# A change to a kernel

A Trainium2 kernel in Tile. Each change is traced through the code before it is run; then its result is given, and at the end why.

## The inputs

From the reference program:

~~~python
kernel_name = 'mk_prb_d2_jaxref_r4_28a8d3'
~~~

The reference program's inputs, by name, type and shape:

~~~text
L0_attn_hidden_states: float32 [4, 512, 512]
L0_attn_position_ids: int32 [4, 512]
L0_attn_q_w: float32 [512, 512]
L0_attn_k_w: float32 [512, 512]
L0_attn_v_w: float32 [512, 512]
L0_attn_o_w: float32 [512, 512]
L0_attn_W1: float32 [32, 16, 16]
L0_attn_b1: float32 [32, 1, 16]
L0_attn_ttt_norm_weight: float32 [32, 16]
L0_attn_ttt_norm_bias: float32 [32, 16]
L0_attn_ttt_lr_weight: float32 [32, 1, 512]
L0_attn_ttt_lr_bias: float32 [32, 1]
L0_attn_learnable_token_idx: float32 [16]
L0_attn_post_norm_weight: float32 [512]
L0_attn_post_norm_bias: float32 [512]
L0_ffn_gate_w: float32 [1408, 512]
L0_ffn_up_w: float32 [1408, 512]
L0_ffn_down_w: float32 [512, 1408]
L0_ffn_gate_s: float32 [1408]
L0_ffn_up_s: float32 [1408]
L0_ffn_down_s: float32 [512]
L1_attn_W_DKV: float32 [512, 128]
L1_attn_b_DKV: float32 [128]
L1_attn_W_UK: float32 [128, 2048]
L1_attn_b_UK: float32 [2048]
L1_attn_W_UV: float32 [128, 2048]
L1_attn_b_UV: float32 [2048]
L1_attn_W_DQ: float32 [512, 384]
L1_attn_b_DQ: float32 [384]
L1_attn_W_UQ: float32 [384, 2048]
L1_attn_b_UQ: float32 [2048]
L1_attn_W_QR: float32 [128, 64]
L1_attn_W_KR: float32 [128, 64]
L1_attn_W_O: float32 [2048, 512]
L1_attn_b_O: float32 [512]
L1_ffn_gate_up_proj: float32 [4, 512, 1024]
L1_ffn_down_proj: float32 [4, 512, 512]
~~~

## The kernel

This version passes the check below. Parts that the changes do not touch are left out, as marked.

~~~python
import math
from contextlib import ExitStack
from itertools import chain
import numpy as np
import concourse.bass as bass
import concourse.tile as tile
from concourse import mybir
from concourse.masks import make_identity
from concourse._compat import with_exitstack
F32 = mybir.dt.float32
AF = mybir.ActivationFunctionType
ALU = mybir.AluOpType
AX = mybir.AxisListType
PSUM = bass.MemoryType.PSUM
P = 128
B, L, HS = 4, 512, 512
NT = B * L
NC = HS // P
NH, HD, K = 32, 16, 16
NM = L // K
NG = 16
W2 = NG * HD
CH = 4
CT = CH * K
NCHUNK = NM // CH
CW = B * CT
# ... lines 27 to 34 stand in the diff
NI = INTER // P
H, D, KVC, QC, RD = 16, 128, 128, 384, 64
HALF = RD // 2
THETA = 10000.0
NHG = 4
HPG = H // NHG
KQ = P - HALF
E, EI = 4, 512
@with_exitstack
def trunk_kernel(ctx: ExitStack, tc: tile.TileContext, a: dict, out: bass.AP):
    nc = tc.nc
    const = ctx.enter_context(tc.tile_pool(name="const", bufs=1))
    def load(pool, name, shape, src=None, eng=None):
        t = pool.tile(shape, F32, tag=name, name=name)
        (eng or nc.sync).dma_start(out=t, in_=a[name] if src is None else src)
        return t
    ident = const.tile([P, P], F32, tag="ident", name="ident")
    make_identity(nc, ident)
    eps_ln = const.tile([P, 1], F32, tag="eps_ln", name="eps_ln")
    nc.vector.memset(eps_ln, LN_EPS)
    dram = ctx.enter_context(tc.tile_pool(name="dram", bufs=1, space=bass.MemoryType.DRAM))
    yd = dram.tile([B, L, HS], F32, tag="yd", name="yd")
    xe_d = dram.tile([2 * NCHUNK, P, NC, E, 32], F32, tag="xe_d", name="xe_d")
    lat_d = dram.tile([1 + QC // P, P, B, NCHUNK, CT], F32, tag="lat_d", name="lat_d")
    bo = const.tile([P, HS], F32, tag="bo", name="bo")
# ... lines 60 to 63 left out
    with ExitStack() as px:
        one = px.enter_context(tc.tile_pool(name="b_one", bufs=1))
        wk = px.enter_context(tc.tile_pool(name="b_wk", bufs=2))
        ps_pj = px.enter_context(tc.tile_pool(name="b_pspj", bufs=2, space=PSUM))
        ps_ff = px.enter_context(tc.tile_pool(name="b_psff", bufs=2, space=PSUM))
        ps_dn = px.enter_context(tc.tile_pool(name="b_psdn", bufs=1, space=PSUM))
        ps_st = px.enter_context(tc.tile_pool(name="b_psst", bufs=1, space=PSUM))
        quarters = [slice(32 * q, 32 * q + 32) for q in range(4)]
        def mm(out, lhsT, rhs, start=True, stop=True):
            nc.tensor.matmul(out, lhsT=lhsT, rhs=rhs, start=start, stop=stop, skip_group_check=True)
        def psum():
            return ps_pj.tile([P, 512], F32, tag="pj", name="pj")
        xTs, xns = {}, {}
        def load_rows(t, src, ch, u):
            for b2 in range(2):
                nc.sync.dma_start(
                    out=t[b2 * CT : (b2 + 1) * CT, :], in_=src[2 * u + b2, ch * CT : (ch + 1) * CT, :]
                )
        def row_norm(dst, src, nm):
            st = wk.tile([P, 6], F32, tag="ln_st", name=f"ln_st{nm}")
            mv = wk.tile([P, 2], F32, tag="ln_mv", name=f"ln_mv{nm}")
            nc.vector.bn_stats(out=st, in_=src)
            nc.vector.bn_aggr(out=mv, in_=st)
            rs = wk.tile([P, 1], F32, tag="ln_rs", name=f"ln_rs{nm}")
            nc.scalar.activation(rs, mv[:, 1:2], AF.Sqrt, bias=eps_ln, scale=1.0)
            nc.vector.reciprocal(rs, rs)
            nc.vector.tensor_scalar(dst, src, mv[:, 0:1], rs, ALU.subtract, ALU.mult)
        def transposed(src):
            pt = psum().rearrange("p (c t) -> p c t", c=NC)
            for c in range(NC):
                nc.tensor.transpose(pt[:, c, :], src[:, c * P : (c + 1) * P], ident)
            return pt
        def norm_rows(ch):
            for u in range(2):
                xt = wk.tile([P, HS], F32, tag="xt", name=f"xt{ch}_{u}", bufs=4)
                load_rows(xt, a["x"], ch, u)
                row_norm(xt, xt, f"{ch}_{u}")
                xns[ch, u] = xt
        def norm_turn(ch):
            xTs[ch] = wk.tile([P, NC, CW], F32, tag="xT", name=f"xT{ch}", bufs=3)
            for u in range(2):
                nc.scalar.copy(xTs[ch][:, :, u * P : (u + 1) * P], transposed(xns.pop((ch, u))))
                yield 0.6
        norm_rows(0)
        wk_w = load(one, "wk", [P, NC, HS], a["wk"].rearrange("(c p) o -> p c o", p=P))
        wvl = one.tile([P, NC, HS + NS * 4], F32, tag="wv", name="wvl")
        wv_w = wvl[:, :, :HS]
# ... lines 111 to 113 left out
        row = {nm: wk.tile([P, HS], F32, tag="yf", name=f"row_{nm}", bufs=4)[:1] for nm in ("gamma", "beta", "dsc", "small")}
        rows_small = row["small"][:, : P + K]
        for name in ("gamma", "beta"):
            nc.scalar.dma_start(
                out=row[name].rearrange("o (be al x) -> o be al x", be=NC, al=4),
                in_=by_head(name).rearrange("al be h d -> be al (h d)").unsqueeze(0),
            )
        nc.scalar.dma_start(out=rows_small[:, :P], in_=a["lrb"].rearrange("p o -> o p"))
        nc.scalar.dma_start(out=rows_small[:, P:], in_=a["tok"].unsqueeze(0))
        bones = load(one, "bones", [P, P], eng=nc.scalar)
        m2 = load(one, "m2", [P, 2], eng=nc.scalar)
        gamma_row = wk.tile([P, HS], F32, tag="xr", name="gamma_row")
        gbeta_row = one.tile([P, HS], F32, tag="gbeta_row", name="gbeta_row")
        lrw = load(one, "lrw", [P, NC, P], a["lrw"].rearrange("(c p) m -> p c m", p=P))
        wq_w = load(one, "wq", [P, NC, HS], a["wq"].rearrange("(c p) o -> p c o", p=P))
        one_row = one.tile([1, P], F32, tag="one_row", name="one_row")
        nc.vector.memset(one_row, 1.0)
        def spread_row(dst, src):
            pr = psum()[:, : src.shape[-1]]
            mm(pr, one_row, src)
# ... lines 134 to 141 left out
        for h in range(2):
            r = slice(4 * h, 4 * h + 4)
# ... lines 144 to 146 left out
            for j, name in enumerate(("gamma", "b1")):
                nc.gpsimd.dma_start(out=tok8[r, j], in_=by_head(name)[:, :, h].rearrange("al be d -> be al d"))
        w0 = one.tile([P, NC, HD], F32, tag="w0", name="w0")
        for al in range(4):
            for h in range(2):
                src = a["W1"].rearrange("p (be bp h d) -> p be bp h d", be=4, bp=2, h=2)
                p0 = 32 * al + 16 * h
                nc.gpsimd.dma_start(out=w0[p0 : p0 + 16], in_=src[32 * al : 32 * al + 16, :, 0, h, :])
# ... lines 155 to 159 left out
        nc.vector.tensor_mul(wv_w, wv_w, gamma_row.unsqueeze(1).to_broadcast([P, NC, HS]))
        nc.vector.tensor_copy(
            wvl[:, :, HS:].rearrange("p c (s al) -> p c s al", s=NS),
# ... lines 163 to 166 left out
        for _ in norm_turn(0):
            pass
        rows_d = [dram.tile([CH, NS, K, B, RW], F32, tag=f"rows{ch}", name=f"rows{ch}") for ch in range(NCHUNK)]
        z_d = [dram.tile([NC * P, B, CT], F32, tag=f"z{ch}", name=f"z{ch}") for ch in range(NCHUNK)]
        k1, q1, rows = {}, {}, {}
        def features(ch, w, got, tag, bufs):
            t = got[ch] = wk.tile([P, NC, CW], F32, tag=tag, name=f"{tag}_{ch}", bufs=bufs)
            for be in range(NC):
                pp = psum()[:, :CW]
                for c in range(NC):
                    mm(pp, w[:, c, be * P : (be + 1) * P], xTs[ch][:, c, :], c == 0, c == NC - 1)
                nc.scalar.copy(t[:, be, :], pp)
                yield 1.72
# ... lines 180 to 183 left out
        def token_tile(ch, u):
            t = wk.tile([P, NS, RW], F32, tag="rows", name=f"rows_{ch}_{u}")
            view = t.rearrange("p (be h) x -> p be h x", h=2)
            tcols = slice(u * P, (u + 1) * P)
            def split(ap):
                return ap.rearrange("p (be al h d) -> p be al h d", be=NC, al=4, h=2)
            pk = psum()
            for be in range(NC):
                nc.tensor.transpose(pk[:, be * P : (be + 1) * P], k1[ch][:, be, tcols], ident)
            for h in range(2):
                nc.scalar.copy(
                    view[:, :, h, 0:64].rearrange("p be (al d) -> p be al d", d=HD), split(pk)[:, :, :, h, :]
                )
            yield 0.6
            half = HS // 2
            for e2, cols in enumerate((slice(0, half), slice(half, HS + NS * 4))):
                n = cols.stop - cols.start
                pv = psum()[:, :n]
                for c in range(NC):
                    mm(pv, xTs[ch][:, c, tcols], wvl[:, c, cols], c == 0, c == NC - 1)
                part = slice(2 * e2, 2 * e2 + 2)
                for h in range(2):
                    nc.vector.tensor_add(
                        view[:, part, h, 64:128].rearrange("p be (al d) -> p be al d", d=HD),
                        pv[:, :half].rearrange("p (be al h d) -> p be al h d", be=2, al=4, h=2)[:, :, :, h, :],
                        split(gbeta_row)[:, part, :, h, :],
                    )
                yield n / 149
            pl = pv[:, half:].rearrange("p (s al) -> p s al", s=NS)
# ... lines 213 to 220 left out
            yield 0.0
        def spread(ap):
            return ap.unsqueeze(2).to_broadcast([P, NG, HD])
        def prepare(n):
# ... lines 225 to 230 left out
            for h in range(2):
                nc.gpsimd.tensor_scalar_mul(sk[:, :, :, h, :], at(k1[ch], slice(0, P)), m2[:, h : h + 1])
            for al, r in enumerate(quarters):
# ... lines 234 to 241 left out
            return dict(
                sk=sk.rearrange("p b be h t -> p (b be) (h t)"), km=km.rearrange("p b al h d -> p (b al) (h d)"), kv=kv
            )
        def weights_out(n):
            flat = wacc.rearrange("p b be d -> p (b be) d")
            for al, r in enumerate(quarters):
                (nc.vector.tensor_copy if al < 2 else nc.scalar.copy)(wq_bd[r, :, al, :HD], flat[r])
# ... lines 249 to 252 left out
        def first_product(n, pre):
            pz = ps_st.tile([P, NG, 2 * HD], F32, tag="pz", name=f"pz_{n}")
            mm(pz[:, :, :HD], bones, gsum.rearrange("p b al d -> p (b al) d"), True, False)
            for b in range(B):
                for be, r in enumerate(quarters):
                    mm(
# ... lines 259 to 265 left out
        def gradient(n, pz, pre):
            z = pz[:, :, :HD]
            s = wk.tile([P, NG], F32, tag="s", name=f"s_{n}")
            nc.vector.tensor_reduce(s, z, AX.X, ALU.add)
            xh = wk.tile([P, NG, HD], F32, tag="xh", name=f"xh_{n}", bufs=1)
            nc.vector.scalar_tensor_tensor(xh, spread(s), -1.0 / HD, z, ALU.mult, ALU.add)
# ... lines 272 to 274 left out
            nc.vector.tensor_reduce(v, sq, AX.X, ALU.add)
            r = wk.tile([P, NG], F32, tag="r", name=f"r_{n}")
            nc.scalar.activation(r, v, AF.Sqrt, bias=eps_ttt, scale=1.0 / HD)
# ... lines 278 to 284 left out
            nc.vector.tensor_mul(
                by_batch(pair[:, 0]),
                by_batch(xh),
                g2.rearrange("p al d -> p (al d)").unsqueeze(1).to_broadcast([P, B, 4 * HD]),
# ... lines 289 to 292 left out
            nc.vector.tensor_reduce(
                s12.rearrange("p k g -> p (k g)"), pair.rearrange("p k g d -> p (k g) d"), AX.X, ALU.add
            )
            u = wk.tile([P, NG, HD], F32, tag="u", name=f"u_{n}", bufs=1)
            nc.vector.scalar_tensor_tensor(u, spread(s12[:, 0, :]), -1.0 / HD, pair[:, 0], ALU.mult, ALU.add)
            nc.vector.tensor_mul(xh, xh, spread(s12[:, 1, :]))
            nc.vector.scalar_tensor_tensor(u, xh, -1.0 / HD, u, ALU.mult, ALU.add)
# ... lines 300 to 302 left out
        def update(n, g, pre):
            for be, r in enumerate(quarters):
                (nc.vector.tensor_copy if be < 2 else nc.scalar.copy)(g_bd[r, :, be, :], g[r])
            for b in range(B):
                for al, r in enumerate(quarters):
                    mm(
# ... lines 309 to 315 left out
            nc.vector.scalar_tensor_tensor(flat, g, ntok, flat, ALU.mult, ALU.add)
        zch, zbs = {}, {}
        def queries_out(n, wh):
            po = ps_st.tile([P, NC, 4, K + 1], F32, tag="pso", name=f"pso_{n}")
            for b, r in enumerate(quarters):
                for be in range(NC):
                    mm(po[r, be, :, :K], wh[:, 4 * b + be, :], wq_bd[:, 4 * b + be, :, HD:], be == 0, False)
            return po
        def out_operands(n, g, pz):
# ... lines 325 to 327 left out
            for be, r in enumerate(quarters):
                nc.vector.scalar_tensor_tensor(
# ... lines 330 to 332 left out
                    mneg[r].unsqueeze(1).to_broadcast([32, NG, K]),
                    ALU.add,
                    ALU.mult,
                )
            return gh
        def emit_out(n, po, gh):
            ch, i = divmod(n, CH)
            for al in range(4):
                for b, r in enumerate(quarters):
                    mm(
# ... lines 343 to 353 left out
            if i == CH - 1:
                dst = z_d[ch].rearrange("(x hd) b t -> hd x b t", hd=32)
                for b, r in enumerate(quarters):
# ... lines 357 to 361 left out
        dsc = one.tile([P, HS], F32, tag="dsc", name="dsc")
        nc.gpsimd.dma_start(out=row["dsc"], in_=a["dsc"].unsqueeze(0))
        hid, yf = {}, {}
        def gate_up(ch, i):
            if i == 0:
                hid[ch] = wk.tile([P, NI, CW], F32, tag="hid", name=f"hid_{ch}", bufs=1)
            pf = ps_ff.tile([P, 2, CW], F32, tag="pf", name=f"pf_{ch}_{i}")
            for j, nm in enumerate(("wg", "wu")):
                w = wk.tile([P, NC, P], F32, tag=nm, name=f"{nm}_{ch}_{i}")
                nc.sync.dma_start(out=w, in_=a[nm][i])
                for c in range(NC):
                    mm(pf[:, j, :], w[:, c, :], xTs[ch][:, c, :], c == 0, c == NC - 1)
            sg = wk.tile([P, CW], F32, tag="sg", name=f"sg_{ch}_{i}")
            nc.scalar.activation(sg, pf[:, 0, :], AF.Silu, scale=gs[:, i : i + 1])
            nc.vector.scalar_tensor_tensor(
                hid[ch][:, i, :], pf[:, 1, :], us[:, i : i + 1], sg, ALU.mult, ALU.mult
            )
            yield 3.43
        def down(ch, u):
            xr = wk.tile([P, HS], F32, tag="xr", name=f"xr_{ch}_{u}")
            load_rows(xr, a["x"], ch, u)
            pd = ps_dn.tile([P, HS], F32, tag="pd", name=f"pd_{ch}_{u}")
            for i in range(NI):
                w = wk.tile([P, HS], F32, tag="wd", name=f"wd_{ch}_{u}_{i}", bufs=4)
                nc.sync.dma_start(out=w, in_=a["wd"][i * P : (i + 1) * P, :])
                mm(pd, hid[ch][:, i, u * P : (u + 1) * P], w, i == 0, i == NI - 1)
                if i in (3, 7):
                    yield 3.43
            t = wk.tile([P, HS], F32, tag="yf", name=f"yf_{ch}_{u}", bufs=4)
# ... lines 391 to 394 left out
            yield 2.57
        ch8 = one.tile([NS, 4, 32], F32, tag="ch8", name="ch8")
        for j, name in enumerate(("gamma", "beta")):
# ... lines 398 to 404 left out
        wo = one.tile([P, NC, HS], F32, tag="wo", name="wo")
        onesd = one.tile([P, P], F32, tag="onesd", name="onesd")
        nc.vector.memset(onesd, 1.0 / HS)
        brow = one.tile([P, HS], F32, tag="brow", name="brow")
        def finish_constants():
            nc.sync.dma_start(out=wo, in_=a["wo"].rearrange("(c p) o -> p c o", p=P))
            spread_row(dsc, row["dsc"])
            pt = psum()[:, :NS]
            nc.tensor.transpose(pt, ch8.rearrange("s al x -> s (al x)"), ident[:NS, :NS])
            nc.vector.tensor_copy(by_ch, pt)
            yield 1.0
            pr = psum()
            for c in range(NC):
                pnb_b = wk.tile([P, P], F32, tag="pnb_b", name=f"pnb_b{c}")
                nc.vector.tensor_copy(pnb_b, pnb[:, c : c + 1].to_broadcast([P, P]))
                mm(pr, pnb_b, wo[:, c, :], c == 0, c == NC - 1)
            nc.vector.tensor_copy(brow, pr)
# ... lines 422 to 450 stand in the diff
            return t[:, 0]
        def finish(ch):
            store = nc.sync if ch + 1 < NCHUNK else nc.scalar
            zb = zbs.pop(ch)
            sq = wk.tile([P, NC, CW], F32, tag="pn_sq", name=f"pn_sq_{ch}", bufs=1)
            nc.scalar.activation(sq, zb, AF.Square)
            for j in range(2):
                half = zb[:, 2 * j : 2 * j + 2].rearrange("p c t -> p (c t)")
                pv = psum()
                mm(pv, bones, sq[:, 2 * j : 2 * j + 2].rearrange("p c t -> p (c t)"))
                rs = wk.tile([P, 512], F32, tag="pn_rs", name=f"pn_rs_{ch}_{j}", bufs=1)
                nc.scalar.activation(rs, pv, AF.Sqrt, bias=eps_ttt, scale=1.0 / HD)
                nc.vector.reciprocal(rs, rs)
                nc.vector.tensor_mul(half, half, rs)
            for be in range(NC):
                nc.scalar.activation(
                    zb[:, be], zb[:, be], AF.Identity, bias=beta_ch[:, be : be + 1], scale=gamma_ch[:, be : be + 1]
                )
            nc.gpsimd.tensor_add(zb, zb, q1[ch])
            yield 1.72
            pm = psum()[:, :CW]
            mm(pm, onesd, over_blocks(sq, zb))
            nc.vector.tensor_sub(zb, zb, pm.unsqueeze(1).to_broadcast([P, NC, CW]))
            nc.scalar.activation(sq, zb, AF.Square)
            over_blocks(sq, sq)
            yield 0.43
            pt = psum()
            rt = wk.tile([P, 2], F32, tag="pn_rt", name=f"pn_rt_{ch}")
            for u in range(2):
                mm(pt[:, u : u + 1], sq[:, 0, u * P : (u + 1) * P], onesd[:, :1])
            nc.scalar.activation(rt, pt[:, :2], AF.Sqrt, bias=eps_ttt, scale=1.0)
            nc.vector.reciprocal(rt, rt)
            for u in range(2):
                po = psum()
                for be in range(NC):
                    mm(po, zb[:, be, u * P : (u + 1) * P], wo[:, be, :], be == 0, be == NC - 1)
                t = yf.pop((ch, u))
                nc.vector.scalar_tensor_tensor(t, po, rt[:, u : u + 1], t, ALU.mult, ALU.add)
# ... lines 489 to 492 left out
                xt = wk.tile([P, HS], F32, tag="xt", name=f"x1_{ch}_{u}", bufs=4)
                row_norm(xt, t, f"1_{ch}_{u}")
                xns[ch, u] = xt
                yield 4.4
            if ch >= NCHUNK - 2:
                t = wk.tile([P, NC, CW], F32, tag="xT", name=f"xl_{ch}", bufs=3)
                part = parts[ch] = t.rearrange("p c w -> p (c w)").rearrange("p (u c e x) -> p u c e x", u=2, c=NC, e=E)
            for u in range(2):
                if ch >= NCHUNK - 2:
                    xs = part[:, u]
                else:
                    xs = wk.tile([P, NC, E, 32], F32, tag="xs", name=f"xs_{ch}_{u}")
                nc.scalar.copy(xs, transposed(xns.pop((ch, u))).rearrange("p c (j e) -> p c e j", e=E))
                store.dma_start(out=xe_d[2 * ch + u], in_=xs)
                yield 0.6
        parts, lw = {}, []
        def latent_operands():
            wd = a["W_DKV"].rearrange("(c p) o -> p c o", p=P)
            lw.append(load(one, "lrw", [P, NC, KVC], wd))
            wd = a["W_DQ"].rearrange("(c p) o -> p c o", p=P)
            for o in (slice(0, 2 * P), slice(2 * P, QC)):
# ... lines 514 to 516 left out
                nc.sync.dma_start(out=t, in_=wd[:, :, o])
                lw.extend(t[:, :, i * P : (i + 1) * P] for i in range(n // P))
        def latent_rows(k):
            t = parts[2 * k, 2 * k + 1] = one.tile([P, 4, NC, E, 32], F32, tag=("wk", "wv", "wq")[k], name=f"xl_{k}")
            for i in range(4):
                nc.sync.dma_start(out=t[:, i], in_=xe_d[4 * k + i])
        def latents(key):
            part = parts.pop(key)
            ks = key if isinstance(key, tuple) else (key,)
            n = len(ks)
            for m, w in enumerate(lw):
                pl = psum()[:, : n * CW]
                for c in range(NC):
                    mm(pl, w[:, c, :], part[:, :, c], c == 0, c == NC - 1)
                st = wk.tile([P, 512], F32, tag="xs", name=f"lat_{ks[0]}_{m}")
# ... lines 532 to 540 stand in the diff
                yield 1.72 * n
        lat_b = one.tile([P, 1 + QC // P], F32, tag="lat_b", name="lat_b")
        nc.gpsimd.dma_start(out=lat_b[:, :1], in_=a["b_DKV"])
        nc.gpsimd.dma_start(out=lat_b[:, 1:], in_=a["b_DQ"])
        def between(ch):
            fin = finish(ch - 1) if ch > 0 else iter(())
            if ch + 1 == NCHUNK:
                latent_operands()
            for i in range(NI):
                yield from gate_up(ch, i)
                if ch + 1 == NCHUNK and i in (2, 5, 8):
                    latent_rows(i // 3)
                if i == NI - 3:
# ... lines 554 to 560 stand in the diff
                    norm_turn(ch + 1), keys(ch + 1), token_tile(ch + 1, 0), token_tile(ch + 1, 1), queries(ch + 1)
                )
            else:
                yield from fin
            for u in range(2):
                dn = down(ch, u)
                for j in range(3):
# ... lines 568 to 574 stand in the diff
            if ch + 2 < NCHUNK:
                norm_rows(ch + 2)
            if ch + 1 == NCHUNK:
                for key in sorted(parts, key=str):
                    yield from latents(key)
        def take(it, k):
            for _ in range(k):
                v = next(it, None)
                if v is not None:
                    yield v
        done = {0}
        work = chain(*(between(ch) for ch in range(NCHUNK)))
        due = 0.0
        def fill(us):
            nonlocal due
            due += us
            while due > 0 and (v := next(work, None)) is not None:
                due -= v
        norm_rows(1)
        for _ in chain(keys(0), token_tile(0, 0), token_tile(0, 1), queries(0)):
            pass
        nc.vector.tensor_add(tok, tok, tinv)
        nc.vector.tensor_scalar(tok, tok, 0.0, 1.0 / HD, ALU.max, ALU.mult)
# ... lines 598 to 604 left out
        pt = psum()[:, :P]
        mm(pt, sel8, tok8.rearrange("s j al d -> s (j al d)"))
        nc.vector.tensor_copy(by_tok.rearrange("p j al d -> p (j al d)"), pt)
        g2, b0 = by_tok[:, 0], by_tok[:, 1]
        nc.vector.tensor_mul(g2, g2, g2)
        def centre(t):
            s = one.tile([P, 4], F32, tag="cen", name="cen")
            nc.vector.tensor_reduce(s, t, AX.X, ALU.add)
            nc.vector.scalar_tensor_tensor(
                t, s.unsqueeze(2).to_broadcast([P, 4, HD]), -1.0 / HD, t, ALU.mult, ALU.add
            )
        centre(w0)
        centre(b0)
        wacc = ps_st.tile([P, B, NC, HD], F32, tag="wacc", name="wacc")
        mm(wacc, ident, w0.unsqueeze(1).to_broadcast([P, B, NC, HD]))
        gsum = one.tile([P, B, 4, HD], F32, tag="gsum", name="gsum")
        nc.vector.tensor_scalar_mul(gsum, b0.unsqueeze(1).to_broadcast([P, B, 4, HD]), 1.0 / HD)
        def zeroed(name, shape):
            t = one.tile(shape, F32, tag=name, name=name)
# ... lines 624 to 628 left out
        for be, r in enumerate(quarters):
            nc.vector.tensor_copy(a_bd[r, :, be, K : K + 1], ntok[r].unsqueeze(1).to_broadcast([32, NG, 1]))
# ... lines 631 to 638 left out
        for h in range(2):
            nc.vector.tensor_scalar(b0h[:, :, h, :], b0, m2[:, h : h + 1], 1.0 / HD, ALU.mult, ALU.mult)
        pb = psum()
        for b in range(B):
            for al in range(4):
                mm(
                    pb[quarters[b], :NG].rearrange("p (be al) -> p be al", be=4)[:, :, al],
# ... lines 646 to 648 left out
        nc.vector.tensor_copy(bias_o, pb[:, :NG])
        fill(START)
        pre = prepare(0)
        for n in range(NM):
# ... lines 653 to 657 left out
            gaps = GAPS if n // CH + 1 < NCHUNK else LAST_GAPS
            fill(gaps[0])
            update(n, g, pre)
            fill(gaps[1])
            emit_out(n, po, gh)
            fill(gaps[2])
            if n + 1 < NM:
                while (n + 1) // CH not in done:
                    fill(1.0)
                pre = prepare(n + 1)
        fin = finish(NCHUNK - 1)
# ... lines 669 to 675 stand in the diff
    lat = ctx.enter_context(tc.tile_pool(name="lat", bufs=1, reuse_waits="tile"))
    ckv = lat.tile([P, B, L], F32, tag="ckv", name="ckv")
    cq = lat.tile([P, QC // P, B, L], F32, tag="cq", name="cq")
    scale = 1.0 / math.sqrt(D)
    trig_k = lat.tile([P, L], F32, tag="trig_k", name="trig_k")
    trig_q = lat.tile([P, L], F32, tag="trig_q", name="trig_q")
    wqr = lat.tile([P, RD], F32, tag="W_QR", name="W_QR")
    wkr = lat.tile([P, RD], F32, tag="W_KR", name="W_KR")
# ... lines 684 to 694 stand in the diff
            tc.keep_in_program_order(nc.sync.dma_start(**kw))
        def gates(e):
            gu = gate_w[e] if e < 2 else (wg, one)[e % 2].tile([P, NC, 2 * EI], F32, tag=f"gu{e % 2}", name=f"gu_{e}")
            fetch(out=gu, in_=a["gu"][e].rearrange("(c p) o -> p c o", p=P))
            return gu
        def downs(e):
            dn = wk.tile([P, EI // P, HS], F32, tag="dn", name=f"dn_{e}")
            fetch(out=dn, in_=a["dn"][e].rearrange("(c p) o -> p c o", p=P))
            return dn
        gu = gate_w[0]
        nc.gpsimd.dma_start(out=gu, in_=a["gu"][0].rearrange("(c p) o -> p c o", p=P))
        xe = wg.tile([P, 2 * NCHUNK, NC, E, 32], F32, tag="xe", name="xe")
        for k in range(2 * NCHUNK):
            if k < 2 * NCHUNK - 2:
# ... lines 709 to 711 left out
        ws = {0: (gu, downs(0))}
# ... lines 713 to 716 left out
                )
        def by_chunk(ap):
            return ap.rearrange("p (k b j) -> p k b j", k=NCHUNK, b=B)
        def by_batch(ap):
            return ap.rearrange("p b (k j) -> p k b j", k=NCHUNK)
        for b in range(B):
            fetch(out=y[b], in_=rows_of(yd, b))
        for e in range(E):
            gu, dn = ws.pop(e)
            if e + 1 < E:
                ws[e + 1] = gates(e + 1), downs(e + 1)
# ... lines 728 to 733 stand in the diff
                    nc.sync.dma_start(
                        out=trig_k[RD:, :].rearrange("p (k e j) -> p k e j", k=NCHUNK, e=E)[:, :, k],
                        in_=a["trig"][:, k * P : (k + 1) * P].rearrange("p (k j) -> p k j", k=NCHUNK),
                    )
                nc.sync.dma_start(out=ckv, in_=lat_d[0].rearrange("p b k x -> p b (k x)"))
                for i in range(QC // P):
# ... lines 740 to 748 stand in the diff
                nc.vector.tensor_mul(
                    by_batch(inter[:, i].rearrange("p (b j) -> p b j", b=B)), by_chunk(pu), by_chunk(sg)
                )
            for b in range(B):
                po = psp.tile([P, HS], F32, tag="po", name=f"epo_{e}_{b}")
                for i in range(EI // P):
                    nc.tensor.matmul(
                        po,
                        lhsT=inter[:, i, b * P : (b + 1) * P],
                        rhs=dn[:, i, :],
                        start=(i == 0),
# ... lines 760 to 771 stand in the diff
                for b in range(B):
                    pt = psp.tile([P, E, P], F32, tag="pa", name=f"lv_tr_{b}")
                    for k in range(E):
                        nc.tensor.transpose(pt[:, k, :], ckv[:, b, k * P : (k + 1) * P], ident)
                    nc.scalar.copy(lv[:, b], pt)
    with ExitStack() as px:
# ... lines 778 to 817 stand in the diff
            nc.vector.scalar_tensor_tensor(
                t1[RD:mid, :], ps[RD:mid, :], bias[RD:mid, :], trig[RD:mid, :], ALU.add, ALU.mult
            )
            t2 = wk.tile([P, L], F32, tag="t2", name=f"t2_{nm}")
            nc.vector.scalar_tensor_tensor(
                t2[RD:mid, :], ps[mid:, :], bias[mid:, :], trig[mid:, :], ALU.add, ALU.mult
            )
            nc.gpsimd.tensor_sub(t[RD:mid, :], t1[RD:mid, :], t2[RD:mid, :])
        def queries_keys(hg, b, h, w):
            nm = f"{hg}_{b}_{h}"
            hh = hg * HPG + h
            kT = wk.tile([P, L], F32, tag="kT", name=f"kT_{nm}")
            pk = ps_pj.tile([P, L], F32, tag="pj", name=f"pk_{nm}")
            nc.tensor.matmul(pk, lhsT=w["uk"][:, h, :], rhs=ckv[:, b, :], start=True, stop=True)
            nc.scalar.activation(kT[:RD, :], pk[:RD, :], AF.Identity, bias=buk[:RD, hh : hh + 1], scale=1.0)
            rotate(kT, pk, buk[:, hh : hh + 1], trig_k, f"k{nm}")
            qT = wk.tile([P, L], F32, tag="qT", name=f"qT_{nm}")
            pq = ps_pj.tile([P, L], F32, tag="pj", name=f"pq_{nm}")
# ... lines 836 to 842 stand in the diff
            return qT, kT
        def probabilities(qT, kT, i, nm):
            ps = ps_sc.tile([P, L], F32, tag="sc", name=f"sc_{nm}_{i}")
            nc.tensor.matmul(ps, lhsT=qT[:KQ, i * P : (i + 1) * P], rhs=kT[:KQ, :], start=True, stop=True)
            mx = wk.tile([P, 1], F32, tag="mx", name=f"mx_{nm}_{i}", bufs=4)
            nc.vector.tensor_reduce(mx, ps, AX.X, ALU.max, negate=True)
            sm = wk.tile([P, 1], F32, tag="sm", name=f"sm_{nm}_{i}", bufs=4)
            pr = wk.tile([P, L], F32, tag="pr", name=f"prob_{nm}_{i}", bufs=4)
            nc.scalar.activation(pr, ps, AF.Exp, bias=mx, scale=1.0, accum_out=sm)
            nc.vector.reciprocal(sm, sm)
            nc.scalar.mul(pr, pr, sm)
            return pr
        def softmax(qT, kT, nm):
            tt = wk.tile([P, L // 32, 2, E, K], F32, tag="tt", name=f"tt_{nm}")
            for i in range(E):
                pr = probabilities(qT, kT, i, nm)
# ... lines 859 to 862 left out
        def turned_at_once(prs, nm):
            prT = wk.tile([P, E, 8, E, K], F32, tag="prT", name=f"prT_{nm}", bufs=3)
            for i, pr in enumerate(prs):
                pt = ps_sc.tile([P, E, P], F32, tag="sc", name=f"tr_{nm}_{i}")
                for k in range(E):
                    tc.keep_in_program_order(nc.tensor.transpose(pt[:, k, :], pr[:, k * P : (k + 1) * P], ident))
                (nc.vector.tensor_copy if i % 2 else nc.scalar.copy)(
                    prT[:, :, :, i, :], pt.rearrange("p k (x j) -> p k x j", j=K)
                )
            return prT.rearrange("p k x i j -> p k (x i j)")
        def turn(tt, nm):
            prT = wk.tile([P, E, E, P], F32, tag="prT", name=f"prT_{nm}", bufs=3)
            src = tt.rearrange("p (k kq) e i j -> p k kq (e i j)", kq=4)
            for qb in range(4):
                for kq in range(4):
                    nc.sync.dma_start(
                        out=prT[32 * kq : 32 * kq + 32, :, qb, :], in_=src[32 * qb : 32 * qb + 32, :, kq, :]
                    )
            return prT.rearrange("p k qb x -> p k (qb x)")
        def context(prT, b, ctxT, h, nm, pool=ps_pj, tag="pj"):
            pc = pool.tile([P, L], F32, tag=tag, name=f"pc_{nm}")
# ... lines 884 to 889 left out
            nc.scalar.copy(
# ... lines 891 to 893 left out
        def project_out(hg, b, w, ctxT, heads, po):
            for e in range(E):
                if heads[0] == 0:
                    po[e] = ps_pj.tile([P, HS], F32, tag="pj", name=f"po_{hg}_{b}_{e}")
                for h in heads:
                    ins = nc.tensor.matmul(
                        po[e],
                        lhsT=ctxT[:, h, e * P : (e + 1) * P],
                        rhs=w["vo"][:, h, :],
                        start=(h == 0),
                        stop=(h == HPG - 1),
                    )
                    if len(heads) < HPG:
                        tc.keep_in_program_order(ins)
                if heads[-1] == HPG - 1:
                    nc.vector.tensor_add(y[b][:, e, :], po.pop(e), y[b][:, e, :])
                    if hg == NHG - 1:
# ... lines 911 to 923 stand in the diff
                last = [probabilities(*qk[i - 1], k, f"{i - 1}") for k in range(E)]
            elif 0 <= i - 1 < len(units):
                probs[i - 1] = turn(softmax(*qk.pop(i - 1), f"{i - 1}"), f"{i - 1}")
            if i >= 3:
                hg, b, h = units[i - 3]
# ... lines 929 to 934 stand in the diff
        context(probs.pop(len(units) - 2), B - 1, at[1], HPG - 2, "next", ps_sc, "sc")
        prT = turned_at_once(last, "last")
        project_out(NHG - 1, B - 1, *at, range(HPG - 2, HPG - 1), po)
        context(prT, B - 1, at[1], HPG - 1, "last", ps_sc, "sc")
        project_out(NHG - 1, B - 1, *at, range(HPG - 1, HPG), po)
def _constants():
    p = np.arange(P)
    b2, t = (p // 16) % 2, p % 16
    i = np.arange(K)
    same = b2[:, None] == np.arange(2)[None, :]
    causal = t[:, None] <= i[None, :]
    inv_freq = np.float32(1.0) / np.float32(THETA) ** (np.arange(0, RD, 2, dtype=np.float32) / np.float32(RD))
# ... lines 947 to 955 left out
def _layout(inp):
    p = np.arange(P)
    q, r16 = p // 32, p % 16
    hg, bp, h2 = np.meshgrid(np.arange(4), np.arange(2), np.arange(2), indexing="ij")
    head = hg.reshape(-1)[None, :] * 8 + q[:, None] * 2 + h2.reshape(-1)[None, :]
# ... lines 961 to 966 left out
    perm = np.concatenate([np.arange(RD, D), np.arange(RD)])
    cols = (np.arange(H)[:, None] * D + perm[None, :]).reshape(-1)
# ... lines 969 to 972 left out
    return {
# ... lines 974 to 989 left out
        "wd": inp["L0_ffn_down_w"].T,
# ... lines 991 to 995 left out
        "W_UK": inp["L1_attn_W_UK"][:, cols],
        "b_UK": by_part(inp["L1_attn_b_UK"][cols]),
        "W_UV": inp["L1_attn_W_UV"],
        "b_UV": inp["L1_attn_b_UV"],
        "W_DQ": inp["L1_attn_W_DQ"],
        "b_DQ": by_part(inp["L1_attn_b_DQ"]),
        "W_UQ": inp["L1_attn_W_UQ"][:, cols],
# ... lines 1003 to 1005 left out
        "W_O": inp["L1_attn_W_O"],
        "b_O": inp["L1_attn_b_O"],
# ... lines 1008 to 1010 left out
def kernel(**inputs):
    import concourse.bacc as _bacc
    from concourse.bass_utils import run_bass_kernel_spmd as _run
# ... lines 1014 to 1016 left out
    for name, v in {**_layout(given), **_constants()}.items():
        v = np.ascontiguousarray(v)
        arrays[f"in_{name}"] = v
        args[name] = nc.dram_tensor(f"in_{name}", v.shape, mybir.dt.from_np(v.dtype), kind="ExternalInput").ap()
    out = nc.dram_tensor("out_0", (B, L, HS), F32, kind="ExternalOutput").ap()
# ... lines 1022 to 1025 left out
~~~

## The check

Each version is built for the chip and then run in the instruction-level simulator with its race detector on. The run must end, and the outputs must be finite and agree with the reference within bounds. A version can fail by a data race, a semaphore race, a deadlock, NaN or inf, wrong values, a read of memory that it has not written, or a refusal by the build. The simulator fills memory that was never written with NaN and refuses most reads of bytes that still belong to an earlier tile. Tile gives a tile its slot at its first write; tiles of one tag take their slots in the order in which the code first writes them, while other ready work may be reordered; a deadlock over slots is found when the kernel is built.

## Change 1, to the kernel above

~~~diff
--- before.py
+++ after.py
@@ -27,8 +27,8 @@
 NS = 8
 RW = 2 * 64 + 4
 START = 20.0
-GAPS, LAST_GAPS = (11.0, 4.0, 8.0), (10.0, 4.0, 5.0)
-LAST_FINISH = (9.0, 17.0, 5.0)
+GAPS, LAST_GAPS = (11.0, 3.0, 8.0), (10.0, 3.0, 7.0)
+LAST_FINISH = (10.0, 14.0, 7.0, 0.0, 3.0, 1.0)
 TTT_EPS = 1e-6
 LN_EPS = 1e-5
 INTER = 1408
@@ -422,29 +422,6 @@
             for c in range(NC):
                 nc.vector.tensor_scalar_mul(wo[:, c, :], wo[:, c, :], pnw[:, c : c + 1])
             yield 3.43
-        ones32 = one.tile([P, P], F32, tag="ones32", name="ones32")
-        nc.vector.memset(ones32, 1.0 / 32)
-        buv16 = one.tile([H, D], F32, tag="buv16", name="buv16")
-        nc.gpsimd.dma_start(out=buv16, in_=a["b_UV"].rearrange("(h d) -> h d", d=D))
-        buv_b = one.tile([P, H, 32], F32, tag="buv_b", name="buv_b")
-        nc.gpsimd.dma_start(out=bo, in_=a["b_O"].unsqueeze(0).to_broadcast([P, HS]))
-        def value_bias(hg):
-            if hg == 0:
-                pt = psum()[:, :H]
-                nc.tensor.transpose(pt, buv16, ident[:H, :H])
-                nc.vector.tensor_copy(buv_b, pt.unsqueeze(2).to_broadcast([P, H, 32]))
-            pb = psum()
-            for h, r in enumerate(quarters):
-                w = wk.tile([P, HS], F32, tag="wd", name=f"wob_{hg}_{h}", bufs=4)
-                nc.sync.dma_start(out=w, in_=a["W_O"][(4 * hg + h) * D : (4 * hg + h + 1) * D, :])
-                mm(pb[r], buv_b[:, 4 * hg + h, :], w)
-            part = wk.tile([P, HS], F32, tag="xt", name=f"bo_part{hg}", bufs=4)
-            nc.vector.tensor_copy(part, pb)
-            yield 1.3
-            pb = psum()
-            mm(pb, ones32, part)
-            nc.vector.tensor_add(bo, pb, bo)
-            yield 0.86
         def over_blocks(t, z):
             nc.vector.tensor_add(t[:, :2], z[:, :2], z[:, 2:])
             nc.vector.tensor_add(t[:, 0], t[:, 0], t[:, 1])
@@ -532,9 +509,11 @@
                 view = pl.rearrange("p (k u e b j) -> p k u e b j", k=n, u=2, e=E, b=2)
                 to = st[:, : n * CW].rearrange("p (b k e j) -> p b k e j", b=B, k=n, e=E)
                 for b in range(B):
-                    nc.scalar.activation(
-                        to[:, b], view[:, :, b // 2, :, b % 2], AF.Identity, bias=lat_b[:, m : m + 1], scale=1.0
-                    )
+                    part_b = view[:, :, b // 2, :, b % 2]
+                    if m % 2:
+                        nc.vector.tensor_scalar(to[:, b], part_b, lat_b[:, m : m + 1], None, ALU.add)
+                    else:
+                        nc.scalar.activation(to[:, b], part_b, AF.Identity, bias=lat_b[:, m : m + 1], scale=1.0)
                 nc.scalar.dma_start(
                     out=lat_d[m][:, :, ks[0] : ks[0] + n], in_=to.rearrange("p b k e j -> p b k (e j)")
                 )
@@ -554,7 +533,6 @@
                     yield from take(fin, 1)
             if ch == 0:
                 yield from finish_constants()
-            extra = value_bias(ch - 1) if 1 <= ch <= NHG else iter(())
             nxt = iter(())
             if ch + 1 < NCHUNK:
                 nxt = chain(
@@ -568,7 +546,6 @@
                     yield from take(nxt, 2)
                     yield from take(dn, 1)
                     yield from take(fin, 1)
-            yield from extra
             yield from nxt
             done.add(ch + 1)
             yield from fin
@@ -669,7 +646,7 @@
         for us in LAST_FINISH:
             fill(us)
             next(fin)
-        for _ in chain(work, fin, latents(NCHUNK - 1)):
+        for _ in chain(latents(NCHUNK - 1), work):
             pass
     ypool = ctx.enter_context(tc.tile_pool(name="ypool", bufs=1, reuse_waits="tile"))
     y = [ypool.tile([P, E, HS], F32, tag=f"y{b}", name=f"y{b}") for b in range(B)]
@@ -684,11 +661,74 @@
     buk = lat.tile([P, H], F32, tag="b_UK", name="b_UK")
     buq = lat.tile([P, H], F32, tag="b_UQ", name="b_UQ")
     lv = lat.tile([P, B, E, KVC], F32, tag="lv", name="lv")
+    quarters = [slice(32 * q, 32 * q + 32) for q in range(4)]
+    buv = lat.tile([P, H], F32, tag="b_UV", name="b_UV")
+    bo_part = lat.tile([P, HS], F32, tag="bo_part", name="bo_part")
+    ones = lat.tile([P, P], F32, tag="ones", name="ones")
+    nc.gpsimd.memset(ones, 1.0)
+    ups = ["uk"] + [f"uq{i}" for i in range(QC // P)]
+    def group_tiles(pool, hg):
+        w = {nm: pool.tile([P, HPG, D], F32, tag=nm, name=f"{nm}_{hg}", bufs=1) for nm in ups}
+        w["vo"] = pool.tile([P, HPG, HS], F32, tag="vo", name=f"vo_{hg}", bufs=1)
+        return w
+    def fold(w, hg, wk, psum, bufs):
+        c = slice(hg * HPG * D, (hg + 1) * HPG * D)
+        srcs = [a["W_UK"][:, c]] + [a["W_UQ"][i * P : (i + 1) * P, c] for i in range(QC // P)]
+        for nm, src in zip(ups, srcs):
+            nc.sync.dma_start(out=w[nm][:, :, :RD], in_=src.rearrange("p (h d) -> p h d", h=HPG)[:, :, :RD])
+        srcs.append(a["W_UV"][:, c])
+        raws, turned, ows = {}, {}, {}
+        def output_rows(h):
+            ows[h] = wk.tile([P, HS], F32, tag="ow", name=f"ow_{hg}_{h}", bufs=2)
+            nc.sync.dma_start(out=ows[h], in_=a["W_O"][(hg * HPG + h) * D : (hg * HPG + h + 1) * D, :])
+        n = len(srcs)
+        for i in range(n + 2):
+            if 0 <= i - 2 < n - 1:
+                wt, wr, to = turned.pop(i - 2), wkr if i == 2 else wqr, w[ups[i - 2]]
+                pw = psum(f"pw_{hg}_{i}").rearrange("p (h d) -> p h d", h=HPG)[:, :, :RD]
+                for h in range(HPG):
+                    nc.tensor.matmul(pw[:, h, :], lhsT=wt[:, h, :], rhs=wr, start=True, stop=True)
+                nc.scalar.copy(to[:, :, RD:], pw)
+            if 0 <= i - 1 < n:
+                t = turned[i - 1] = wk.tile([P, HPG, P], F32, tag="wt", name=f"wt_{hg}_{i - 1}", bufs=bufs)
+                nc.vector.transpose(
+                    out=t.rearrange("p h c -> p (h c)"), in_=raws.pop(i - 1).rearrange("p h c -> p (h c)")
+                )
+            if i < n:
+                raw = raws[i] = wk.tile([P, HPG, P], F32, tag="raw", name=f"raw_{hg}_{i}", bufs=bufs)
+                view = srcs[i].rearrange("(cq r) (h dq d) -> dq r h cq d", r=32, h=HPG, dq=4)
+                for dq, r in enumerate(quarters):
+                    for h in range(HPG):
+                        nc.sync.dma_start(
+                            out=raw[r, h].rearrange("r (cq d) -> r cq d", cq=4), in_=view[dq, :, h]
+                        )
+            if i >= n:
+                output_rows(i - n)
+            yield
+        wt = turned.pop(n - 1)
+        for h in range(HPG):
+            pv = psum(f"pvo_{hg}_{h}")
+            nc.tensor.matmul(pv, lhsT=wt[:, h, :], rhs=ows[h], start=True, stop=True)
+            nc.scalar.copy(w["vo"][:, h, :], pv)
+            hh = hg * HPG + h
+            if hh == 0:
+                nc.vector.tensor_scalar_mul(bo_part, ows[h], buv[:, :1])
+            else:
+                nc.vector.scalar_tensor_tensor(bo_part, ows[h], buv[:, hh : hh + 1], bo_part, ALU.mult, ALU.add)
+            if h + 2 < HPG:
+                output_rows(h + 2)
+            if h == 1:
+                yield
+        if hg == NHG - 1:
+            pb = psum("pbo")
+            nc.tensor.matmul(pb, lhsT=ones, rhs=bo_part, start=True, stop=True)
+            nc.vector.tensor_add(bo, pb, bo)
     with ExitStack() as px:
         one = px.enter_context(tc.tile_pool(name="d_one", bufs=1, reuse_waits="tile"))
         wk = px.enter_context(tc.tile_pool(name="d_wk", bufs=2, reuse_waits="tile"))
         wg = px.enter_context(tc.tile_pool(name="d_wg", bufs=1, reuse_waits="tile"))
         psp = px.enter_context(tc.tile_pool(name="d_ps", bufs=2, space=PSUM))
+        ps_gu = px.enter_context(tc.tile_pool(name="d_psgu", bufs=2, space=PSUM))
         gate_w = [one.tile([P, NC, 2 * EI], F32, tag="gu1", name="gu_1")]
         gate_w.insert(0, wg.tile([P, NC, 2 * EI], F32, tag="gu0", name="gu_0"))
         def fetch(**kw):
@@ -728,6 +768,10 @@
             if e == 1:
                 nc.sync.dma_start(out=wqr, in_=a["W_QR"])
                 nc.sync.dma_start(out=wkr, in_=a["W_KR"])
+                buv16 = wk.tile([H, D], F32, tag="buv16", name="buv16", bufs=1)
+                nc.sync.dma_start(out=buv16, in_=a["b_UV"].rearrange("(h d) -> h d", d=D))
+                w0 = group_tiles(lat, 0)
+                first = fold(w0, 0, wk, lambda nm: psp.tile([P, 512], F32, tag="pa", name=nm), 1)
                 nc.sync.dma_start(out=buk, in_=a["b_UK"])
                 nc.sync.dma_start(out=buq, in_=a["b_UQ"])
                 for k in range(E):
@@ -740,9 +784,11 @@
                     nc.sync.dma_start(out=cq[:, i], in_=lat_d[1 + i].rearrange("p b k x -> p b (k x)"))
             inter = wk.tile([P, EI // P, B * P], F32, tag="inter", name=f"inter_{e}")
             for i in range(EI // P):
-                pg = psp.tile([P, B * P], F32, tag="pg", name=f"epg_{e}_{i}")
+                if e > 1:
+                    next(first, None)
+                pg = ps_gu.tile([P, B * P], F32, tag="pg", name=f"epg_{e}_{i}")
                 product(e, pg, gu, i * P)
-                pu = psp.tile([P, B * P], F32, tag="pu", name=f"epu_{e}_{i}")
+                pu = ps_gu.tile([P, B * P], F32, tag="pu", name=f"epu_{e}_{i}")
                 product(e, pu, gu, EI + i * P)
                 sg = wk.tile([P, B * P], F32, tag="sg", name=f"esg_{e}_{i}")
                 nc.scalar.activation(sg, pg, AF.Silu)
@@ -760,12 +806,16 @@
                         stop=(i == EI // P - 1),
                     )
                 nc.vector.tensor_add(y[b][:, e, :], po, y[b][:, e, :])
-                nc.gpsimd.tensor_add(y[b][:, e, :], y[b][:, e, :], bo)
+            if e in (1, 2):
+                next(first, None)
             if e == 1:
                 for wr, bias in ((wkr, buk), (wqr, buq)):
                     pb = psp.tile([P, 512], F32, tag="pa", name="pb")
                     nc.tensor.matmul(pb[RD:, :H], lhsT=wr, rhs=bias, start=True, stop=True)
                     nc.vector.tensor_copy(bias[RD:, :], pb[RD:, :H])
+                pb = psp.tile([P, 512], F32, tag="pa", name="pbuv")
+                nc.tensor.transpose(pb[:, :H], buv16, ident[:H, :H])
+                nc.vector.tensor_copy(buv, pb[:, :H])
                 nc.vector.tensor_scalar_mul(buq[:RD, :], buq[:RD, :], scale)
                 nc.vector.tensor_scalar_mul(trig_q[RD:, :], trig_k[RD:, :], scale)
             if e == 2:
@@ -778,40 +828,6 @@
         wk = px.enter_context(tc.tile_pool(name="e_wk", bufs=2, reuse_waits="tile"))
         ps_pj = px.enter_context(tc.tile_pool(name="e_pspj", bufs=4, space=PSUM))
         ps_sc = px.enter_context(tc.tile_pool(name="e_pssc", bufs=4, space=PSUM))
-        def turned(w, nm):
-            pt = ps_pj.tile([P, HPG, P], F32, tag="pj", name=f"ptw_{nm}")
-            for h in range(HPG):
-                nc.tensor.transpose(pt[:, h, :], w[:, h, :], ident)
-            t = wk.tile([P, HPG, P], F32, tag="wt", name=f"wt_{nm}")
-            nc.scalar.copy(t, pt)
-            return t
-        def group_weights(hg):
-            c = slice(hg * HPG * D, (hg + 1) * HPG * D)
-            def loaded(name, src, bufs=2):
-                t = wk.tile([P, HPG, src.shape[-1] // HPG], F32, tag=name, name=f"{name}_{hg}", bufs=bufs)
-                nc.sync.dma_start(out=t, in_=src.rearrange("p (h d) -> p h d", h=HPG))
-                return t
-            def fold(w, wr, nm):
-                wt = turned(w, f"{nm}_{hg}")
-                pw = ps_pj.tile([P, HPG, RD], F32, tag="pj", name=f"pw_{nm}_{hg}")
-                for h in range(HPG):
-                    nc.tensor.matmul(pw[:, h, :], lhsT=wt[:, h, :], rhs=wr, start=True, stop=True)
-                nc.scalar.copy(w[:, :, RD:], pw)
-            uk = loaded("uk", a["W_UK"][:, c])
-            uq = [loaded(f"uq{i}", a["W_UQ"][i * P : (i + 1) * P, c]) for i in range(QC // P)]
-            uv = loaded("uv", a["W_UV"][:, c], bufs=1)
-            ow = wk.tile([P, HPG, HS], F32, tag="ow", name=f"ow_{hg}", bufs=1)
-            nc.sync.dma_start(out=ow, in_=a["W_O"][c, :].rearrange("(h p) o -> p h o", p=P))
-            fold(uk, wkr, "uk")
-            for i in range(QC // P):
-                fold(uq[i], wqr, f"uq{i}")
-            uvt = turned(uv, f"uv_{hg}")
-            vo = wk.tile([P, HPG, HS], F32, tag="vo", name=f"vo_{hg}")
-            for h in range(HPG):
-                pv = ps_pj.tile([P, HS], F32, tag="pj", name=f"pvo_{hg}_{h}")
-                nc.tensor.matmul(pv, lhsT=uvt[:, h, :], rhs=ow[:, h, :], start=True, stop=True)
-                nc.scalar.copy(vo[:, h, :], pv)
-            return dict(uk=uk, uq=uq, vo=vo)
         def rotate(t, ps, bias, trig, nm):
             mid = RD + HALF
             t1 = wk.tile([P, L], F32, tag="t1", name=f"t1_{nm}")
@@ -836,7 +852,7 @@
             nq = QC // P
             for i in range(nq):
                 nc.tensor.matmul(
-                    pq, lhsT=w["uq"][i][:, h, :], rhs=cq[:, i, b, :], start=(i == 0), stop=(i == nq - 1)
+                    pq, lhsT=w[f"uq{i}"][:, h, :], rhs=cq[:, i, b, :], start=(i == 0), stop=(i == nq - 1)
                 )
             nc.scalar.activation(qT[:RD, :], pq[:RD, :], AF.Identity, bias=buq[:RD, hh : hh + 1], scale=scale)
             rotate(qT, pq, buq[:, hh : hh + 1], trig_q, f"q{nm}")
@@ -911,13 +927,17 @@
                         nc.sync.dma_start(out=rows_of(out, b)[:, e], in_=y[b][:, e])
         units = [(hg, b, h) for hg in range(NHG) for b in range(B) for h in range(HPG)]
         ws, cs, qk, probs = {}, {}, {}, {}
-        ws[0] = group_weights(0)
+        folds = iter(())
+        ws[0] = w0
         for i in range(len(units) + 1):
             if i < len(units):
                 hg, b, h = units[i]
                 if h == 0:
                     if b == 1 and hg + 1 < NHG:
-                        ws[hg + 1] = group_weights(hg + 1)
+                        ws[hg + 1] = group_tiles((lat, wk)[(hg + 1) % 2], hg + 1)
+                        folds = fold(
+                            ws[hg + 1], hg + 1, wk, lambda nm: ps_pj.tile([P, 512], F32, tag="pj", name=nm), 2
+                        )
                     cs[hg, b] = wk.tile([P, HPG, L], F32, tag="ctxT", name=f"ctxT_{hg}_{b}")
                 qk[i] = queries_keys(hg, b, h, ws[hg])
             if i == len(units):
@@ -929,6 +949,11 @@
                 context(probs.pop(i - 3), b, cs[hg, b], h, f"{i - 3}")
                 if h == HPG - 1:
                     project_out(hg, b, ws[hg], cs[hg, b], range(HPG), {})
+            if i % HPG != 0:
+                next(folds, None)
+            if 0 <= i - len(units) + HPG * B < HPG * B:
+                b, e = divmod(i - len(units) + HPG * B, HPG)
+                nc.gpsimd.tensor_add(y[b][:, e, :], y[b][:, e, :], bo)
         at = ws[NHG - 1], cs[NHG - 1, B - 1]
         po = {}
         project_out(NHG - 1, B - 1, *at, range(HPG - 2), po)
~~~

### Trace

1. The hunks, in order:
- Constants: `GAPS`, `LAST_GAPS`; `LAST_FINISH` grows from 3 to 6 entries.
- `ones32`, `buv16`, `buv_b`, the load of `bo` and `value_bias` are removed (tags `wd`, `xt`; PSUM tag `pj`).
- `latents`: odd `m` goes to VectorE, reading PSUM `pl` and writing `st`.
- `between`: `extra` goes.
- Tail: `chain(latents(NCHUNK - 1), work)`.
- `lat` gains `buv`, `bo_part`, `ones`, group tiles; `fold` is new.
- PSUM `pg`, `pu` move to `ps_gu`.
- `e == 1` loads `buv16`, makes `w0` and `first`; `next(first, None)` calls are added.
- The `bo` addition leaves the expert loop; `buv` is made by a transpose.
- `turned` and `group_weights` go; `w["uq"][i]` becomes `w[f"uq{i}"]`.
- The unit loop makes groups through `group_tiles`, steps `folds`, and adds `bo` at the end.

2. `LAST_FINISH` against the yields of `finish`. Printed yields: 1.72, 0.43, 4.4 for each of two `u`, 0.6 for each of two `u`, which is six. Six calls of `next(fin)` reach the sixth, after the last `store.dma_start`. Nothing printed follows that yield. Lines 489 to 492 are left out; the printed yields match the six entries.

3. Does `latents(NCHUNK - 1)` clash with `sorted(parts, key=str)` in `between(7)`? `parts[7]` is set on the fifth `next(fin)`. If `work` reaches the sorted call earlier, key 7 is absent from its list; if it does so after the chain starts, key 7 has been popped. Only the `fill(1.0)` before the sixth `next` could catch it in between. Whether it does depends on tuned sums not fully printed, so this stays a small open risk.

4. `nc.vector.tensor_scalar(to[:, b], part_b, lat_b[:, m : m + 1], None, ALU.add)` has one PSUM tensor input, a `[P, 1]` fp32 scalar and an SBUF output. One PSUM tensor input is what the Trainium skill's PSUM page allows VectorE. The sum equals Identity plus bias. Closed.

5. PSUM of the expert phase: `psp` holds `pa`, `po` at 2 buffers, `ps_gu` holds `pg`, `pu` at 2. That is 8 banks of 2 KiB, all eight. `pbuv` and `pw` reuse `pa`. Closed.

6. SBUF in the attention phase, bytes per partition.
- `lat`: 8192 + 24576 + 4096 + 512 + 192 + 8192 + 2048 + 512 + 16384 = 64704.
- `ypool`: 32768. `const`, printed tiles: about 2592.
- `e_wk`: `tt` 16384, `prT` 24576, `kT`/`qT`/`t1`/`t2` 16384, `pr` 8192, `mx`/`sm` 256, `ctxT` 16384, group tiles 16384, `raw`/`wt`/`ow` 12288, sum 110848.

The total is 210912 against about 208 KiB. The printed tiles fit, by about 1,900 bytes.

7. Does `fold` turn the weights correctly? `raw[r, h]` at quarter `dq` holds row `cq*32 + r`, column `dq*32 + d`, at partition `dq*32 + r`, column `cq*32 + d`. The Trainium skill's VectorE page says the transpose works on independent 32×32 blocks. The result at partition `dq*32 + d`, column `cq*32 + r` is `src[cq*32 + r, h, dq*32 + d]`, the full transpose. The matmuls then match the old `turned` path. Closed.

8. Slots in `fold` with `bufs=1`: n = 5. At i = 1 `raw0` is transposed before `raw1` is written. At i = 2 `wt0` is read by the matmuls before `wt1` is written. At i = 5 `wt3` is consumed, then `wt4` is written; i = 6 only loads an `ow`. `ow` has two slots; rows 2 and 3 load after the reads of rows 0 and 1. No cycle.

9. Is each fold complete before use? It has 7 loop yields plus one at `h == 1`, so 9 calls. `first` gets 1 after e = 1, 4 + 1 in e = 2, 4 in e = 3: 10. For group 1, created at i = 4, steps fall at 5, 6, 7, 9, 10, 11, 13, 14, 15: nine, and use begins at i = 16. Group 2 spans 21 to 31, group 3 spans 37 to 47. Exact fit.

10. Reuse of group tiles: group 2 takes `lat` slots at i = 20; the last read of group 0 is the `project_out` at i = 18. Group 3 takes `wk` slots at i = 36; group 1 is last read at i = 34. No deadlock appears.

11. `buv`: `buv16` is loaded at e = 1, transposed at the end of e = 1, and first read in step 8 of `first`, during e = 3. `bo_part` is written by `tensor_scalar_mul` at `hh == 0` before its accumulations. `ones` is memset. These new names all have writers.

12. Who writes `bo`? Its tile is `bo = const.tile([P, HS], F32, tag="bo", name="bo")`. The printed write in the passing code is `nc.gpsimd.dma_start(out=bo, in_=a["b_O"].unsqueeze(0).to_broadcast([P, HS]))`, in the removed block. The old `nc.vector.tensor_add(bo, pb, bo)` relied on it.

After the change, `fold` for `hg == NHG - 1` runs `nc.vector.tensor_add(bo, pb, bo)` at i = 47. That adds into `bo`, so it reads `bo`. Is the load moved? No `+` line names `b_O`. The `lat` hunk goes from 11 to 74 lines and its 63 added lines are all printed: `buv` is filled, `bo_part` and `ones` are filled, `bo` is not. The `e == 1` hunk loads `W_QR`, `W_KR`, `b_UV`, `b_UK`, `b_UQ`, trig and latents only. Left-out lines 60 to 63 follow the declaration and are unchanged; a write there would have made the removed load redundant, and no printed line suggests one. On the printed lines, the first access to `bo` is an instruction that reads it as an operand and gives it its first write.

13. What follows: the operand bytes of `bo` have no producer on any schedule. They are unwritten bytes, filled with NaN, or bytes of another tile. From i = 48 to 63, `nc.gpsimd.tensor_add(y[b][:, e, :], y[b][:, e, :], bo)` would carry that into every output row. Those additions precede the stores: b = 0 is done at i = 48 to 51, and its rows go out at i = 54. Their order is sound; only the content is not.

14. Weighing: steps 2 and 4 to 11 close, with a thin SBUF margin, and step 3 leaves a small timing-dependent risk. Step 12 is certain on every schedule: the load of `b_O` was deleted with `value_bias` while its accumulation survived. The forecast is a read of `bo` before anything has written it; if the read itself is not stopped, NaN in the outputs is the next form of the same fault.

Verdict before the run: it reads memory that it has not written, or goes out of bounds (chance of passing: 5 in 100).

### Result

The version read memory that it had not written, or went out of bounds.

~~~text
RuntimeError: Attempt to read data for sbuf tensor bo_70 (id: 8) accessed memory that's uninitialized
~~~

## Trying a fix

Step 12 found it: the tensor `bo_70` in the message is the tile `bo`, read as an operand by `nc.vector.tensor_add(bo, pb, bo)` in `fold` after the load of `b_O` went with `value_bias`. The repair restores that broadcast load before any `fold` runs.

~~~diff
--- before.py
+++ after.py
@@ -667,4 +667,5 @@
     ones = lat.tile([P, P], F32, tag="ones", name="ones")
     nc.gpsimd.memset(ones, 1.0)
+    nc.gpsimd.dma_start(out=bo, in_=a["b_O"].unsqueeze(0).to_broadcast([P, HS]))
     ups = ["uk"] + [f"uq{i}" for i in range(QC // P)]
     def group_tiles(pool, hg):
~~~

The load fills all 128 partitions and 512 columns of `bo`, and the `tensor_add` in the last `fold` and the later additions into `y` wait for it as recorded dependencies. It is the removed instruction at a new place and takes no new space, since `bo` already lives in `const`. What remains is a second fault that the stopped read hid, such as a wrong value in the folded bias; the traced steps make that unlikely. Chance of passing: 88 in 100.

The patched version passed the check.

The pass confirms that `bo` lacked its seed, and that neither step 3's risk nor the SBUF margin stopped this run; the patched version was not run on a chip. The patch cures the fault, undoes no other part of the change and takes no new SBUF. The try's cause gives the reader as `nc.vector.tensor_add(bo, pb, bo)`; the message names only the tensor, so that is inferred from the order of the code. No other printed tile needs the same mend.

## Why change 1 failed

The rule comes from the check: a read like this `tensor_add`'s of SBUF bytes that nothing has written is stopped. An accumulation into its own operand needs a seed first.

Before the change the load of `b_O`, beside `value_bias`, protected the same kind of add.

A chip would be harmed (not run): by the code, `b_O` would be missing and whatever bytes lay in `bo` would be added to every output row.

The trace in hindsight. Step 12 decided it: it searched the added lines for `b_O`, found none, and noted that the surviving add reads its own destination. Recounted against the code: six printed yields in `finish`, nine steps per `fold`, the spans 5 to 15, 21 to 31 and 37 to 47, and the sum 210912 of the printed tiles all hold, with about 1,900 bytes left. Two details are false, without effect on the verdict. Step 10 dates the slots of groups 2 and 3 by the `tile()` calls at i = 20 and 36; `fold` is a generator, so their first writes, which take the slots, come at i = 21 and 37 (those of `vo` at i = 30 and 46), still after the last reads. Step 12 says that the `lat` hunk fills `buv`; that hunk only declares and reads it, and the write is `nc.vector.tensor_copy(buv, pb[:, :H])` in a later hunk, as step 11 has it. Steps 2, 6 and 12 lean on left-out lines and say so; the message settles step 12. Step 3's doubt about `parts[7]` is closed by the patched version, which keeps those lines: the order of these Python calls is fixed while the kernel is built, and a second `parts.pop(key)` for key 7 would have ended the build with a `KeyError`.

To carry over. When a block is removed and its computation rebuilt elsewhere, list every tile that the block wrote and that the remaining code still reads, and find the new writer of each; an accumulation such as `nc.vector.tensor_add(bo, pb, bo)` needs its seed, so it does not count as the first writer.
